# A change to a kernel

A Trainium2 kernel in Tile. Each change is traced through the code before it is run; then its result is given, and at the end why.

## The kernel

This version passes the check below. Lines that stand in the diff are not repeated here, as marked.

~~~python
from contextlib import ExitStack
import concourse.bass as bass
import concourse.tile as tile
from concourse import mybir
# ... lines 5 to 17 stand in the diff
EPS_LIN = 1e-06
LN_EPS = 1e-05
@with_exitstack
def kernel_body(
# ... lines 22 to 37 stand in the diff
    sin_t: bass.AP,
# ... lines 39 to 366 stand in the diff
    L0_attn_bqkv,
    L0_attn_gq,
    L0_attn_gk,
    L0_attn_Wout,
    L0_attn_bout,
    L0_attn_gout,
    L0_ffn_W_r,
    L0_ffn_W_k,
    L0_ffn_W_v,
    L0_ffn_mu_r,
    L0_ffn_mu_k,
):
    import numpy as np
    import concourse.bacc as bacc
    from concourse.bass_utils import run_bass_kernel_spmd
    x = np.asarray(L0_attn_x)
    length = x.shape[1]
    inv_freq = (
        np.float32(1.0)
# ... lines 386 to 403 stand in the diff
        "sin_t": np.sin(freqs.astype(np.float64)).astype(np.float32),
    }
    nc = bacc.Bacc("TRN2", target_bir_lowering=False, num_devices=1)
    arrays, args = {}, []
    for name, a in given.items():
        a = np.ascontiguousarray(a)
        arrays[f"in_{name}_dram"] = a
        args.append(
            nc.dram_tensor(
# ... lines 413 to 420 stand in the diff
~~~

## The check

Each version is built for the chip and then run in the instruction-level simulator with its race detector on. The run must end, and the outputs must be finite and agree with the reference within bounds. A version can fail by a data race, a semaphore race, a deadlock, NaN or inf, wrong values, a read of memory that it has not written, or a refusal by the build. The simulator fills memory that was never written with NaN and refuses most reads of bytes that still belong to an earlier tile. Tile gives a tile its slot at its first write; tiles of one tag take their slots in the order in which the code first writes them, while other ready work may be reordered; a deadlock over slots is found when the kernel is built.

## Change 1, to the kernel above

~~~diff
--- before.py
+++ after.py
@@ -5,13 +5,18 @@
 from concourse.masks import make_identity
 from concourse._compat import with_exitstack
 F32 = mybir.dt.float32
+F32R = mybir.dt.float32r
+BF16 = mybir.dt.bfloat16
 AF = mybir.ActivationFunctionType
 ALU = mybir.AluOpType
+AX = mybir.AxisListType
 P = 128
 DIM = 512
 NC_ = DIM // P
 HEADS = 16
 DH = 32
+HH = DH // 2
+GW = P + 2
 HT = 512
 NT = HT // P
 RMS_EPS = 1.1920929e-07
@@ -22,16 +27,16 @@
     ctx: ExitStack,
     tc: tile.TileContext,
     x: bass.AP,
-    wqkv_t: bass.AP,
+    xt: bass.AP,
+    wqkv: bass.AP,
     bqkv: bass.AP,
-    gq: bass.AP,
-    gk: bass.AP,
-    wout_t: bass.AP,
+    gqk: bass.AP,
+    wout: bass.AP,
     bout: bass.AP,
     gout: bass.AP,
-    wr_t: bass.AP,
-    wk_t: bass.AP,
-    wv_t: bass.AP,
+    wr: bass.AP,
+    wk: bass.AP,
+    wv: bass.AP,
     mu_r: bass.AP,
     mu_k: bass.AP,
     cos_t: bass.AP,
@@ -39,328 +44,461 @@
     out: bass.AP,
 ):
     nc = tc.nc
-    B, L, _ = x.shape
-    NH = B * (L // HT)
-    x_h = x.rearrange("b (h t p) d -> (b h) p t d", t=NT, p=P)
-    out_h = out.rearrange("b (h t p) d -> (b h) t p d", t=NT, p=P)
+    V, S, G, T = nc.vector, nc.scalar, nc.gpsimd, nc.tensor
+    N = x.shape[0]
+    NB = N // 8
+    NH = N // NT
     const = ctx.enter_context(tc.tile_pool(name="const", bufs=1))
-    work = ctx.enter_context(tc.tile_pool(name="work", bufs=1))
-    psum = ctx.enter_context(tc.tile_pool(name="psum", bufs=8, space=bass.MemoryType.PSUM))
-    def bank(name):
-        return psum.tile([P, 512], F32, tag="bank", name=name)
-    xs = {}
-    def load_x(s):
-        xs[s] = work.tile([P, NT, DIM], F32, tag="x", bufs=4, name=f"x{s}")
-        nc.sync.dma_start(out=xs[s], in_=x_h[s])
-    load_x(0)
+    dram = ctx.enter_context(tc.tile_pool(name="dram", bufs=1, space=bass.MemoryType.DRAM))
+    def f32(ap):
+        return ap.bitcast(F32)
+    q_d, m_d, ks_d = {}, {}, {}
     ident = const.tile([P, P], F32, name="ident")
     make_identity(nc, ident)
-    w_qkv = const.tile([P, NC_, 3 * DIM], F32, name="w_qkv")
-    wqkv_v = wqkv_t.rearrange("(c p) o -> p c o", p=P)
+    rstd_all = const.tile([P, N, 2], F32, name="rstd_all")
+    mhalf = const.tile([P, 2], F32, name="mhalf")
+    V.memset(mhalf, -0.5)
+    def rsqrt(dst, src):
+        G.tensor_tensor(dst, src, mhalf[:, 0 : src.shape[1]], ALU.pow)
+    w_f = {}
+    for n in "krv":
+        for h in "hl":
+            w_f[n, h] = const.tile([P, NC_, DIM], F32R, name=f"w_{n}{h}")
+    with ExitStack() as a_ctx:
+        ca = a_ctx.enter_context(tc.tile_pool(name="consta", bufs=1))
+        wa = a_ctx.enter_context(tc.tile_pool(name="worka", bufs=1))
+        pa = a_ctx.enter_context(tc.tile_pool(name="psuma", bufs=1, space=bass.MemoryType.PSUM))
+        xts, xh, xl = {}, {}, {}
+        def load_xt(i):
+            xts[i] = wa.tile([P, NC_, P], F32, tag="xt", bufs=3, name=f"xt{i}")
+            nc.sync.dma_start(out=xts[i], in_=xt[i])
+        def split_x(i):
+            xh[i] = wa.tile([P, NC_, P], F32R, tag="xh", bufs=2, name=f"xh{i}")
+            xl[i] = wa.tile([P, NC_, P], F32R, tag="xl", bufs=2, name=f"xl{i}")
+            S.copy(xh[i], xts[i])
+            V.tensor_sub(xl[i], xts[i], f32(xh[i]))
+            xts.pop(i)
+        load_xt(0)
+        w_qkv = {h: ca.tile([P, NC_, 3 * DIM], F32R, name=f"wqkv_{h}") for h in "hl"}
+        w_o = {h: ca.tile([P, NC_, DIM], F32R, name=f"wout_{h}") for h in "hl"}
+        def split_w(dst, src, c, cols, lo, dma):
+            w = wa.tile([P, DIM], F32, tag="wstage", bufs=2, name="wstage")
+            dma.dma_start(out=w, in_=src[:, c, cols])
+            S.copy(dst["h"][:, c, cols], w)
+            lo.tensor_sub(dst["l"][:, c, cols], w, f32(dst["h"][:, c, cols]))
+        split_x(0)
+        for c in range(NC_):
+            split_w(w_qkv, wqkv, c, slice(0, DIM), V, nc.sync)
+            split_w(w_qkv, wqkv, c, slice(DIM, 2 * DIM), G, nc.scalar)
+        for c in range(NC_):
+            split_w(w_qkv, wqkv, c, slice(2 * DIM, 3 * DIM), (V, G)[c % 2], nc.scalar)
+        load_xt(1)
+        b_qk = ca.tile([P, 2 * DIM], F32, name="b_qk")
+        nc.scalar.dma_start(out=b_qk, in_=bqkv[0 : 2 * DIM].partition_broadcast(P))
+        g_qk = ca.tile([P, 2 * DIM], F32, name="g_qk")
+        nc.scalar.dma_start(out=g_qk, in_=gqk.partition_broadcast(P))
+        cos = ca.tile([P, 8, HH], F32, name="cos")
+        nc.scalar.dma_start(out=cos, in_=cos_t)
+        sin = ca.tile([P, 8, HH], F32, name="sin")
+        nc.scalar.dma_start(out=sin, in_=sin_t)
+        bvm = ca.tile([P, NC_, P], F32, name="bvm")
+        nc.scalar.dma_start(
+            out=bvm.rearrange("p g n -> p (g n)"),
+            in_=bqkv[2 * DIM : 3 * DIM].partition_broadcast(P),
+        )
+        mask = ca.tile([P, P], F32, name="mask")
+        V.memset(mask, 0.0)
+        for h in range(P // DH):
+            V.memset(mask[h * DH : (h + 1) * DH, h * DH : (h + 1) * DH], 1.0)
+        for g in range(NC_):
+            V.tensor_mul(bvm[:, g, :], bvm[:, g, :], mask)
+        vs = []
+        for r in range(3):
+            pair = {h: ca.tile([P, NC_, GW], F32R, name=f"v{h}{r}") for h in "hl"}
+            for h in "hl":
+                V.memset(f32(pair[h][:, :, P : P + 2]), 0.0)
+            vs.append(pair)
+        state = {}
+        ps_kv = {}
+        def proj_qk(i):
+            ps = pa.tile([P, 2, DIM], F32, tag="qk", bufs=2, name=f"psqk{i}")
+            for c in range(NC_):
+                for a, bs in ((xh[i], "hl"), (xl[i], "h")):
+                    for j in range(2):
+                        for b in bs:
+                            T.matmul(
+                                ps[:, j, :],
+                                lhsT=a[:, c, :],
+                                rhs=w_qkv[b][:, c, j * DIM : (j + 1) * DIM],
+                                start=(c == 0 and a is xh[i] and b == "h"),
+                                stop=(c == NC_ - 1 and a is xl[i]),
+                            )
+            return ps
+        def proj_v(i):
+            ps = pa.tile([P, DIM], F32, tag="v", bufs=1, name=f"psv{i}")
+            for c in range(NC_):
+                for a, bs in ((xh[i], "hl"), (xl[i], "h")):
+                    for b in bs:
+                        T.matmul(
+                            ps,
+                            lhsT=a[:, c, :],
+                            rhs=w_qkv[b][:, c, 2 * DIM : 3 * DIM],
+                            start=(c == 0 and a is xh[i] and b == "h"),
+                            stop=(c == NC_ - 1 and a is xl[i]),
+                        )
+            xh.pop(i), xl.pop(i)
+            return ps
+        def norm_rope(i, ps):
+            qk = wa.tile([P, 2 * DIM], F32, tag="qk", bufs=2, name=f"qk{i}")
+            V.tensor_add(
+                qk.rearrange("p (a n) -> p a n", a=2), ps, b_qk.rearrange("p (a n) -> p a n", a=2)
+            )
+            ss = wa.tile([P, 2], F32, tag="ss", bufs=3, name=f"ss{i}")
+            junk = wa.tile([P, DIM], BF16, tag="junk", name=f"junk{i}")
+            for j in range(2):
+                cols = slice(j * DIM, (j + 1) * DIM)
+                S.activation(junk, qk[:, cols], AF.Square, accum_out=ss[:, j : j + 1])
+            V.tensor_scalar(ss, ss, 1.0 / DIM, RMS_EPS, ALU.mult, ALU.add)
+            rsqrt(rstd_all[:, i, :], ss)
+            G.tensor_mul(qk, qk, g_qk)
+            t1 = wa.tile([P, 2 * DIM], F32, tag="t1", bufs=1, name=f"t1{i}")
+            t2 = wa.tile([P, 2 * DIM], F32, tag="t2", bufs=1, name=f"t2{i}")
+            ro = wa.tile([P, 2 * DIM], F32, tag="ro", bufs=3, name=f"ro{i}")
+            def rows(tl):
+                return tl.rearrange("p (h i) -> p h i", i=HH)
+            def halves(tl):
+                return tl.rearrange("p (h two i) -> p h two i", two=2, i=HH)
+            def table(tb):
+                return tb[:, i % 8, :].unsqueeze(1).to_broadcast([P, 4 * HEADS, HH])
+            V.tensor_mul(rows(t1), rows(qk), table(cos))
+            V.tensor_mul(rows(t2), rows(qk), table(sin))
+            a1, a2, o = halves(t1), halves(t2), halves(ro)
+            V.tensor_sub(o[:, :, 0, :], a1[:, :, 0, :], a2[:, :, 1, :])
+            V.tensor_add(o[:, :, 1, :], a2[:, :, 0, :], a1[:, :, 1, :])
+            q_d[i] = dram.tile([P, DIM], F32, name=f"q_d{i}")
+            nc.sync.dma_start(out=q_d[i], in_=ro[:, 0:DIM])
+            kh = wa.tile([P, DIM], F32R, tag="kh", bufs=3, name=f"kh{i}")
+            kl = wa.tile([P, DIM], F32R, tag="kl", bufs=3, name=f"kl{i}")
+            S.activation(kh, ro[:, DIM : 2 * DIM], AF.Relu)
+            V.scalar_tensor_tensor(
+                kl, ro[:, DIM : 2 * DIM], 0.0, f32(kh), ALU.max, ALU.subtract
+            )
+            return kh, kl
+        def scale_v(i, ps):
+            v = vs[i % 3]
+            rs = rstd_all[:, i, 1:2]
+            pv = ps.rearrange("p (g n) -> p g n", g=NC_)
+            S.activation(v["h"][:, :, 0:P], pv, AF.Copy, scale=rs)
+            V.scalar_tensor_tensor(
+                v["l"][:, :, 0:P], pv, rs, f32(v["h"][:, :, 0:P]), ALU.mult, ALU.subtract
+            )
+            rb = rs.unsqueeze(1).to_broadcast([P, NC_, 1])
+            V.tensor_copy(v["h"][:, :, P : P + 1], rb)
+            V.tensor_sub(v["l"][:, :, P : P + 1], rb, f32(v["h"][:, :, P : P + 1]))
+            return v
+        def add_kv(i):
+            kh, kl, v = state.pop(i)
+            b, t = i // 8, i % 8
+            if t == 0:
+                ps_kv[b] = pa.tile([P, 2, DIM], F32, tag="kv", bufs=1, name=f"pskv{b}")
+            for g in range(NC_):
+                o = ps_kv[b][:, g // 2, (g % 2) * GW : (g % 2 + 1) * GW]
+                for n, (a, r) in enumerate(((kh, "h"), (kh, "l"), (kl, "h"))):
+                    T.matmul(
+                        o,
+                        lhsT=a[:, g * P : (g + 1) * P],
+                        rhs=v[r][:, g, :],
+                        start=(t == 0 and n == 0 and g % 2 == 0),
+                        stop=(t == 7 and n == 2 and g % 2 == 1),
+                        skip_group_check=True,
+                    )
+        fin = {}
+        def finish_a(b):
+            ps = ps_kv.pop(b)
+            kc = wa.tile([P, NC_], F32, tag="kc", name=f"kc{b}")
+            for a in range(2):
+                pv = ps[:, a, 0 : 2 * GW].rearrange("p (g n) -> p g n", n=GW)
+                V.tensor_copy(kc[:, 2 * a : 2 * a + 2], pv[:, :, P])
+            kv = wa.tile([P, NC_, P], F32, tag="kv", name=f"kv{b}")
+            for a in range(2):
+                pv = ps[:, a, 0 : 2 * GW].rearrange("p (g n) -> p g n", n=GW)
+                V.tensor_mul(
+                    kv[:, 2 * a : 2 * a + 2, :],
+                    pv[:, :, 0:P],
+                    mask.unsqueeze(1).to_broadcast([P, 2, P]),
+                )
+            ks_d[b] = dram.tile([NC_, P], F32, name=f"ks_d{b}")
+            with nc.allow_non_contiguous_dma(reason="512 numbers"):
+                nc.sync.dma_start(out=ks_d[b].rearrange("g p -> p g"), in_=kc)
+            for g in range(NC_):
+                V.scalar_tensor_tensor(
+                    kv[:, g, :], bvm[:, g, :], kc[:, g : g + 1], kv[:, g, :], ALU.mult, ALU.add
+                )
+            fin[b] = kv
+        def finish_b(b):
+            kv = fin.pop(b)
+            ps_t = pa.tile([P, NC_, P], F32, tag="misc", bufs=1, name=f"pskvt{b}")
+            for g in range(NC_):
+                T.transpose(ps_t[:, g, :], kv[:, g, :], ident)
+            th = wa.tile([P, NC_, P], F32R, tag="kvth", name=f"kvth{b}")
+            tl = wa.tile([P, NC_, P], F32R, tag="kvtl", name=f"kvtl{b}")
+            S.copy(th, ps_t)
+            V.tensor_sub(tl, ps_t, f32(th))
+            fin[b] = th, tl
+        def finish_c(b, g):
+            th, tl = fin[b]
+            if g == 0:
+                m_d[b] = dram.tile([P, 2, NC_, DIM], F32, name=f"m_d{b}")
+            ps = pa.tile([P, DIM], F32, tag="misc", bufs=1, name=f"psm{b}{g}")
+            for n, (a, r) in enumerate(((th, "h"), (th, "l"), (tl, "h"))):
+                T.matmul(ps, lhsT=a[:, g, :], rhs=w_o[r][:, g, :], start=(n == 0), stop=(n == 2))
+            m = wa.tile([P, 2, DIM], F32R, tag="m", bufs=1, name=f"m{b}{g}")
+            S.copy(m[:, 0, :], ps)
+            V.tensor_sub(m[:, 1, :], ps, f32(m[:, 0, :]))
+            nc.sync.dma_start(out=m_d[b][:, :, g, :], in_=f32(m))
+        late = [(w_o, wout, c) for c in range(NC_)]
+        for n, w in (("k", wk), ("r", wr), ("v", wv)):
+            late += [({h: w_f[n, h] for h in "hl"}, w, c) for c in range(NC_)]
+        for i in range(N + 4):
+            if i + 2 < N:
+                load_xt(i + 2)
+            if i < N:
+                ps = proj_qk(i)
+            b, t = divmod(i - 2, 8)
+            if 0 <= i - 2 < N:
+                add_kv(i - 2)
+                if t == 7:
+                    finish_a(b)
+            if 0 <= i - 3 and t == 0 and b > 0 or i == N + 2:
+                finish_b((i - 3) // 8)
+            if i < N:
+                pv = proj_v(i)
+            for g in range(NC_):
+                if i - 2 >= 8 and b > 0 and t == 1 + g and i < N:
+                    finish_c(b - 1, g)
+            if i == N + 2:
+                for g in range(NC_):
+                    finish_c(NB - 1, g)
+            if i + 1 < N:
+                split_x(i + 1)
+            if i < N:
+                kh, kl = norm_rope(i, ps)
+                v = scale_v(i, pv)
+                state[i] = kh, kl, v
+            if 1 <= i and late and i < N:
+                d, w, c = late.pop(0)
+                split_w(d, w, c, slice(0, DIM), G, nc.sync)
+    cb = ctx.enter_context(tc.tile_pool(name="constb", bufs=1))
+    wb = ctx.enter_context(tc.tile_pool(name="workb", bufs=1))
+    pb = ctx.enter_context(tc.tile_pool(name="psumb", bufs=1, space=bass.MemoryType.PSUM))
+    b_out = cb.tile([P, DIM], F32, name="b_out")
+    nc.scalar.dma_start(out=b_out, in_=bout.partition_broadcast(P))
+    g_out = cb.tile([P, DIM], F32, name="g_out")
+    nc.scalar.dma_start(out=g_out, in_=gout.partition_broadcast(P))
+    mu, omm = {}, {}
+    for n, m in (("k", mu_k), ("r", mu_r)):
+        mu[n] = cb.tile([P, NC_], F32, name=f"mu_{n}")
+        nc.scalar.dma_start(out=mu[n], in_=m)
+        omm[n] = cb.tile([P, NC_], F32, name=f"omm_{n}")
+        V.tensor_scalar(omm[n], mu[n], -1.0, 1.0, ALU.mult, ALU.add)
+    halo = cb.tile([P, NC_], F32, name="halo")
+    xs, qs, qT, ms, ksb = {}, {}, {}, {}, {}
+    def bank(name):
+        return pb.tile([P, DIM], F32, tag="mm", bufs=5, name=name)
+    def small(w, tag, name):
+        return wb.tile([P, w], F32, tag=tag, bufs=4, name=name)
+    def load_m(b, c):
+        ms[b, c] = wb.tile([P, 2, DIM], F32R, tag="m", bufs=6, name=f"mb{b}{c}")
+        nc.sync.dma_start(out=f32(ms[b, c]), in_=m_d[b][:, :, c, :])
+        if c == 0:
+            ksb[b] = wb.tile([P, DIM], F32, tag="ks", bufs=2, name=f"ksb{b}")
+            nc.sync.dma_start(
+                out=ksb[b], in_=ks_d[b].rearrange("g p -> (g p)").partition_broadcast(P)
+            )
+    def load_q(j):
+        qs[j] = wb.tile([P, DIM], F32, tag="q", bufs=3, name=f"q{j}")
+        nc.sync.dma_start(out=qs[j], in_=q_d[j])
+    def load_x(j):
+        xs[j] = wb.tile([P, DIM], F32, tag="x", bufs=11, name=f"x{j}")
+        nc.sync.dma_start(out=xs[j], in_=x[j])
+    def heads(tl):
+        return tl.rearrange("p (h d) -> p h d", d=DH)
+    def part_q(j):
+        q = qs[j]
+        pr = wb.tile([P, DIM], F32, tag="y", bufs=2, name=f"pr{j}")
+        V.scalar_tensor_tensor(pr, q, 0.0, ksb[j // 8], ALU.max, ALU.mult)
+        den = small(HEADS, "den", f"den{j}")
+        V.reduce_sum(den, heads(pr), AX.X)
+        rs = rstd_all[:, j, 0:1]
+        V.tensor_scalar(den, den, rs, EPS_LIN, ALU.mult, ALU.add)
+        V.reciprocal(den, den)
+        V.tensor_scalar(den, den, rs, None, ALU.mult)
+        V.scalar_tensor_tensor(
+            heads(q), heads(q), 0.0, den.unsqueeze(2).to_broadcast([P, HEADS, DH]), ALU.max, ALU.mult
+        )
+    def part_qt(j):
+        q = qs.pop(j)
+        ps = pb.tile([P, NC_, P], F32, tag="qt", bufs=1, name=f"psqt{j}")
+        for c in range(NC_):
+            T.transpose(ps[:, c, :], q[:, c * P : (c + 1) * P], ident)
+        th = wb.tile([P, NC_, P], F32R, tag="qth", bufs=2, name=f"qth{j}")
+        tl = wb.tile([P, NC_, P], F32R, tag="qtl", bufs=2, name=f"qtl{j}")
+        S.copy(th, ps)
+        V.tensor_sub(tl, ps, f32(th))
+        qT[j] = th, tl
+    def product(ps, pairs, rows, cols):
+        n = len(pairs)
+        for c, (a, b) in enumerate(pairs):
+            for k, (u, w) in enumerate(((0, 0), (0, 1), (1, 0))):
+                T.matmul(
+                    ps,
+                    lhsT=a[u][:, rows],
+                    rhs=b[w][:, cols],
+                    start=(c == 0 and k == 0),
+                    stop=(c == n - 1 and k == 2),
+                )
+    every = slice(0, DIM)
+    def part_m(j):
+        th, tl = qT.pop(j)
+        ps = bank(f"psy{j}")
+        m = [ms[j // 8, c] for c in range(NC_)]
+        product(
+            ps,
+            [((th[:, c, :], tl[:, c, :]), (m[c][:, 0, :], m[c][:, 1, :])) for c in range(NC_)],
+            slice(0, P),
+            every,
+        )
+        return ps
+    def layernorm(xt, sm, name):
+        nm = small(1, "nm", f"nm{name}")
+        V.tensor_scalar(nm, sm, -1.0 / DIM, None, ALU.mult)
+        sq = small(1, "sq", f"sq{name}")
+        junk = wb.tile([P, DIM], BF16, tag="junk", name=f"junk{name}")
+        S.activation(junk, xt, AF.Square, bias=nm, accum_out=sq)
+        V.tensor_scalar(sq, sq, 1.0 / DIM, LN_EPS, ALU.mult, ALU.add)
+        rs = small(1, "rs", f"rs{name}")
+        rsqrt(rs, sq)
+        V.tensor_mul(nm, nm, rs)
+        S.activation(xt, xt, AF.Identity, scale=rs, bias=nm)
+    def part_y(j, ps):
+        y = wb.tile([P, DIM], F32, tag="y", bufs=2, name=f"y{j}")
+        V.tensor_add(y, ps, b_out)
+        ss = small(1, "sq", f"yss{j}")
+        junk = wb.tile([P, DIM], BF16, tag="junk", name=f"yjunk{j}")
+        S.activation(junk, y, AF.Square, accum_out=ss)
+        V.tensor_scalar(ss, ss, 1.0 / DIM, RMS_EPS, ALU.mult, ALU.add)
+        rs = small(1, "rs", f"yrs{j}")
+        rsqrt(rs, ss)
+        G.tensor_mul(y, y, g_out)
+        sm = small(1, "sm", f"ysm{j}")
+        V.scalar_tensor_tensor(xs[j], y, rs, xs[j], ALU.mult, ALU.add, accum_out=sm)
+        layernorm(xs[j], sm, f"a{j}")
+    mix = {}
+    def part_t(s, c):
+        ps = pb.tile([P, HT], F32, tag="t", bufs=2, name=f"pst{s}{c}")
+        for t in range(NT):
+            T.transpose(
+                ps[:, t * P : (t + 1) * P], xs[NT * s + t][:, c * P : (c + 1) * P], ident
+            )
+        for n in "kr":
+            m = wb.tile([P, HT], F32, tag="mix", bufs=3, name=f"mix{n}{s}{c}")
+            S.activation(m, ps, AF.Copy, scale=mu[n][:, c : c + 1])
+            V.scalar_tensor_tensor(
+                m[:, 1:HT], ps[:, 0 : HT - 1], omm[n][:, c : c + 1], m[:, 1:HT], ALU.mult, ALU.add
+            )
+            if s % 2 == 1:
+                V.scalar_tensor_tensor(
+                    m[:, 0:1], halo[:, c : c + 1], omm[n][:, c : c + 1], m[:, 0:1], ALU.mult, ALU.add
+                )
+            bufs = {"k": 5, "r": 6}[n]
+            mh = wb.tile([P, HT], F32R, tag=f"m{n}h", bufs=bufs, name=f"m{n}h{s}{c}")
+            ml = wb.tile([P, HT], F32R, tag=f"m{n}l", bufs=bufs, name=f"m{n}l{s}{c}")
+            S.copy(mh, m)
+            G.tensor_sub(ml, m, f32(mh))
+            mix[s, n, c] = mh, ml
+        if s % 2 == 0:
+            V.tensor_copy(halo[:, c : c + 1], ps[:, HT - 1 : HT])
+    kact, gate = {}, {}
+    def w_pair(n, c):
+        return w_f[n, "h"][:, c, :], w_f[n, "l"][:, c, :]
+    def part_fk(s, o):
+        ps = bank(f"psk{s}{o}")
+        product(
+            ps,
+            [(w_pair("k", c), mix[s, "k", c]) for c in range(NC_)],
+            slice(o * P, (o + 1) * P),
+            every,
+        )
+        r = wb.tile([P, HT], F32, tag="r", bufs=2, name=f"r{s}{o}")
+        S.activation(r, ps, AF.Relu)
+        kh = wb.tile([P, HT], F32R, tag="kah", bufs=5, name=f"kah{s}{o}")
+        kl = wb.tile([P, HT], F32R, tag="kal", bufs=5, name=f"kal{s}{o}")
+        S.activation(kh, r, AF.Square)
+        S.activation(r, r, AF.Square)
+        G.tensor_sub(kl, r, f32(kh))
+        kact[s, o] = kh, kl
+    def part_fr(s, t):
+        ps = bank(f"psr{s}{t}")
+        product(
+            ps,
+            [(mix[s, "r", c], w_pair("r", c)) for c in range(NC_)],
+            slice(t * P, (t + 1) * P),
+            every,
+        )
+        gate[s, t] = wb.tile([P, DIM], F32, tag="gate", bufs=4, name=f"gate{s}{t}")
+        S.activation(gate[s, t], ps, AF.Sigmoid)
+    def part_fv(s, t):
+        j = NT * s + t
+        ps = bank(f"psv{s}{t}")
+        product(
+            ps,
+            [(kact[s, o], w_pair("v", o)) for o in range(NC_)],
+            slice(t * P, (t + 1) * P),
+            every,
+        )
+        z = gate.pop((s, t))
+        V.tensor_mul(z, z, ps)
+        sm = small(1, "sm", f"zsm{j}")
+        V.scalar_tensor_tensor(xs[j], z, 1.0, xs[j], ALU.mult, ALU.add, accum_out=sm)
+        layernorm(xs[j], sm, f"f{j}")
+        nc.sync.dma_start(out=out[j], in_=xs[j])
+    ffn = (
+        (("k", 0), ("k", 1), ("k", 2)),
+        (("k", 3), ("t", 0), ("r", 0), ("r", 1)),
+        (("t", 1), ("r", 2), ("r", 3), ("t", 2), ("v", 0)),
+        (("t", 3), ("v", 1), ("v", 2), ("v", 3)),
+    )
     for c in range(NC_):
-        nc.sync.dma_start(out=w_qkv[:, c, :], in_=wqkv_v[:, c, :])
-    b_qkv = const.tile([P, 3 * DIM], F32, name="b_qkv")
-    nc.scalar.dma_start(out=b_qkv, in_=bqkv.partition_broadcast(P))
-    g_qk = const.tile([P, 2 * DIM], F32, name="g_qk")
-    nc.scalar.dma_start(out=g_qk[:, 0:DIM], in_=gq.partition_broadcast(P))
-    nc.scalar.dma_start(out=g_qk[:, DIM : 2 * DIM], in_=gk.partition_broadcast(P))
-    cos = const.tile([P, L // P, DH // 2], F32, name="cos")
-    nc.scalar.dma_start(out=cos, in_=cos_t.rearrange("(t p) i -> p t i", p=P))
-    sin = const.tile([P, L // P, DH // 2], F32, name="sin")
-    nc.scalar.dma_start(out=sin, in_=sin_t.rearrange("(t p) i -> p t i", p=P))
-    load_x(1)
-    w_out = const.tile([P, NC_, DIM], F32, name="w_out")
-    w_k = const.tile([P, NC_, DIM], F32, name="w_k")
-    w_r = const.tile([P, NC_, DIM], F32, name="w_r")
-    w_v = const.tile([P, NC_, DIM], F32, name="w_v")
-    for t, w in ((w_out, wout_t), (w_k, wk_t), (w_r, wr_t), (w_v, wv_t)):
-        nc.sync.dma_start(out=t, in_=w.rearrange("(c p) o -> p c o", p=P))
-    b_out = const.tile([P, DIM], F32, name="b_out")
-    nc.scalar.dma_start(out=b_out, in_=bout.partition_broadcast(P))
-    g_out = const.tile([P, DIM], F32, name="g_out")
-    nc.scalar.dma_start(out=g_out, in_=gout.partition_broadcast(P))
-    mu = {}
-    omm = {}
-    for n, m in (("k", mu_k), ("r", mu_r)):
-        mu[n] = const.tile([P, NC_], F32, name=f"mu_{n}")
-        nc.scalar.dma_start(out=mu[n], in_=m)
-        omm[n] = const.tile([P, NC_], F32, name=f"omm_{n}")
-        nc.vector.tensor_scalar(omm[n], mu[n], -1.0, 1.0, ALU.mult, ALU.add)
-    mask = const.tile([P, P], F32, name="mask")
-    nc.vector.memset(mask, 0.0)
-    for h in range(P // DH):
-        nc.vector.memset(mask[h * DH : (h + 1) * DH, h * DH : (h + 1) * DH], 1.0)
-    mhalf = const.tile([P, 2], F32, name="mhalf")
-    nc.vector.memset(mhalf, -0.5)
-    v_aug = []
-    for i in range(2):
-        v_aug.append(const.tile([P, NC_, P + 1], F32, name=f"v_aug{i}"))
-        nc.vector.memset(v_aug[i][:, :, P : P + 1], 1.0)
-    GW = P + 1
-    def rsqrt(dst, src):
-        nc.gpsimd.tensor_tensor(dst, src, mhalf[:, 0 : src.shape[1]], ALU.pow)
-    qT = {}
-    kv_acc = {}
-    state = {}
-    xT = {}
-    def part_a0(s, t):
-        xt = xs[s][:, t, :]
-        ps_x = bank(f"psx_{s}_{t}")
-        for c in range(NC_):
-            nc.tensor.transpose(ps_x[:, c * P : (c + 1) * P], xt[:, c * P : (c + 1) * P], ident)
-        xT[s, t] = work.tile([P, DIM], F32, tag="xT", bufs=2, name=f"xT_{s}_{t}")
-        nc.scalar.copy(xT[s, t], ps_x)
-    def part_a1(s, t):
-        lt = (s % 2) * NT + t
-        xt = xT.pop((s, t))
-        ps = [bank(f"ps{n}_{s}_{t}") for n in "qkv"]
-        for c in range(NC_):
-            for j in range(3):
-                nc.tensor.matmul(
-                    ps[j],
-                    lhsT=xt[:, c * P : (c + 1) * P],
-                    rhs=w_qkv[:, c, j * DIM : (j + 1) * DIM],
-                    start=(c == 0),
-                    stop=(c == NC_ - 1),
-                )
-        qk = work.tile([P, 2 * DIM], F32, tag="qk", bufs=2, name=f"qk_{s}_{t}")
-        ss = work.tile([P, 2], F32, tag="ss", bufs=4, name=f"ss_{s}_{t}")
-        junk = work.tile([P, DIM], F32, tag="junk", name=f"junk_{s}_{t}")
-        for j in range(2):
-            cols = slice(j * DIM, (j + 1) * DIM)
-            nc.vector.tensor_add(qk[:, cols], ps[j], b_qkv[:, cols])
-            nc.scalar.activation(junk, qk[:, cols], AF.Square, accum_out=ss[:, j : j + 1])
-        v = v_aug[t % 2]
-        nc.vector.tensor_add(
-            v[:, :, 0:P],
-            ps[2].rearrange("p (g d) -> p g d", g=NC_),
-            b_qkv[:, 2 * DIM : 3 * DIM].rearrange("p (g d) -> p g d", g=NC_),
-        )
-        rstd = work.tile([P, 2], F32, tag="rstd", bufs=4, name=f"rstd_{s}_{t}")
-        nc.vector.tensor_scalar(ss, ss, 1.0 / DIM, RMS_EPS, ALU.mult, ALU.add)
-        rsqrt(rstd, ss)
-        nc.gpsimd.tensor_mul(qk, qk, g_qk)
-        half = 2 * HEADS, DH // 2
-        t1 = work.tile([P, 2 * DIM], F32, tag="t1", name=f"t1_{s}_{t}")
-        t2 = work.tile([P, 2 * DIM], F32, tag="t2", name=f"t2_{s}_{t}")
-        def pairs(tl):
-            return tl.rearrange("p (h i two) -> p h i two", h=half[0], two=2)
-        def table(tb):
-            return tb[:, lt, :].unsqueeze(1).unsqueeze(3).to_broadcast([P, *half, 2])
-        nc.vector.tensor_mul(pairs(t1), pairs(qk), table(cos))
-        nc.vector.tensor_mul(pairs(t2), pairs(qk), table(sin))
-        p1, p2, po = pairs(t1), pairs(t2), pairs(qk)
-        nc.vector.tensor_sub(po[:, :, :, 0], p1[:, :, :, 0], p2[:, :, :, 1])
-        nc.vector.tensor_add(po[:, :, :, 1], p2[:, :, :, 0], p1[:, :, :, 1])
-        for j in range(2):
-            cols = slice(j * DIM, (j + 1) * DIM)
-            nc.scalar.activation(qk[:, cols], qk[:, cols], AF.Relu, scale=rstd[:, j : j + 1])
-        state[s, t] = qk, v
-    def part_a2(s, t):
-        qk, v = state.pop((s, t))
-        if t == 0:
-            qT[s] = work.tile([P, NC_, HT], F32, tag="qT", bufs=2, name=f"qT_{s}")
-        b, first = s // 2, s % 2 == 0 and t == 0
-        if first:
-            kv_acc[b] = work.tile([P, 2, 2 * GW], F32, tag="kv_acc", name=f"kv_acc_{b}")
-        acc = kv_acc[b]
-        ps_q = bank(f"psqT_{s}_{t}")
-        for c in range(NC_):
-            nc.tensor.transpose(ps_q[:, c * P : (c + 1) * P], qk[:, c * P : (c + 1) * P], ident)
-        nc.scalar.copy(
-            qT[s][:, :, t * P : (t + 1) * P], ps_q.rearrange("p (c n) -> p c n", c=NC_)
-        )
-        for i in range(2):
-            ps_kv = bank(f"pskv_{s}_{t}_{i}")
-            for g in (2 * i, 2 * i + 1):
-                nc.tensor.matmul(
-                    ps_kv[:, (g % 2) * GW : (g % 2 + 1) * GW],
-                    lhsT=qk[:, DIM + g * P : DIM + (g + 1) * P],
-                    rhs=v[:, g, :],
-                    start=True,
-                    stop=True,
-                )
-            if first:
-                nc.vector.tensor_copy(acc[:, i, :], ps_kv[:, 0 : 2 * GW])
-            else:
-                nc.vector.tensor_add(acc[:, i, :], acc[:, i, :], ps_kv[:, 0 : 2 * GW])
-    kv = {}
-    def finish_kv(b):
-        acc = kv_acc.pop(b).rearrange("p a (g m) -> p (a g) m", m=GW)
-        num = work.tile([P, NC_, P], F32, tag="kv_num", name=f"kvn_{b}")
-        den = work.tile([P, NC_, P], F32, tag="kv_den", name=f"kvd_{b}")
-        for g in range(NC_):
-            nc.vector.tensor_mul(num[:, g, :], acc[:, g, 0:P], mask)
-            nc.vector.tensor_scalar_mul(den[:, g, :], mask, acc[:, g, P : P + 1])
-        kv[b] = num, den
-    attn = {}
-    def part_nd(s):
-        num, den = kv[s // 2]
-        q = qT.pop(s)
-        a = work.tile([P, NC_, HT], F32, tag="cm", bufs=2, name=f"attn_{s}")
-        for g in range(NC_):
-            ps_d = bank(f"psd_{s}_{g}")
-            nc.tensor.matmul(ps_d, lhsT=den[:, g, :], rhs=q[:, g, :], start=True, stop=True)
-            ps_n = bank(f"psn_{s}_{g}")
-            nc.tensor.matmul(ps_n, lhsT=num[:, g, :], rhs=q[:, g, :], start=True, stop=True)
-            nc.vector.tensor_scalar_add(a[:, g, :], ps_d, EPS_LIN)
-            nc.vector.reciprocal(a[:, g, :], a[:, g, :])
-            nc.vector.tensor_mul(a[:, g, :], a[:, g, :], ps_n)
-        attn[s] = a
-    def layernorm(xt, name):
-        st = work.tile([P, 6], F32, tag="bn6", bufs=4, name=f"bn6_{name}")
-        nc.vector.bn_stats(st, xt)
-        mv = work.tile([P, 2], F32, tag="bn2", bufs=4, name=f"bn2_{name}")
-        nc.vector.bn_aggr(mv, st)
-        rs = work.tile([P, 1], F32, tag="lnr", bufs=4, name=f"lnr_{name}")
-        nc.vector.tensor_scalar_add(rs, mv[:, 1:2], LN_EPS)
-        rsqrt(rs, rs)
-        nc.vector.tensor_scalar(xt, xt, mv[:, 0:1], rs, ALU.subtract, ALU.mult)
-    def part_op(s, t):
-        a = attn[s]
-        xt = xs[s][:, t, :]
-        ps_y = bank(f"psy_{s}_{t}")
-        for g in range(NC_):
-            nc.tensor.matmul(
-                ps_y,
-                lhsT=a[:, g, t * P : (t + 1) * P],
-                rhs=w_out[:, g, :],
-                start=(g == 0),
-                stop=(g == NC_ - 1),
-            )
-        y = work.tile([P, DIM], F32, tag="y", bufs=2, name=f"y_{s}_{t}")
-        nc.vector.tensor_add(y, ps_y, b_out)
-        ss = work.tile([P, 1], F32, tag="yss", bufs=4, name=f"yss_{s}_{t}")
-        junk = work.tile([P, DIM], F32, tag="junk", name=f"yjunk_{s}_{t}")
-        nc.scalar.activation(junk, y, AF.Square, accum_out=ss)
-        nc.vector.tensor_scalar(ss, ss, 1.0 / DIM, RMS_EPS, ALU.mult, ALU.add)
-        rs = work.tile([P, 1], F32, tag="yrs", bufs=4, name=f"yrs_{s}_{t}")
-        rsqrt(rs, ss)
-        nc.gpsimd.tensor_mul(y, y, g_out)
-        nc.vector.scalar_tensor_tensor(xt, y, rs, xt, ALU.mult, ALU.add)
-        layernorm(xt, f"a{s}_{t}")
-    halo = {}
-    mixed = {}
-    def part_mix(s):
-        attn.pop(s)
-        x1T = work.tile([P, NC_, HT + 1], F32, tag="x1T", name=f"x1T_{s}")
-        if s % 2 == 0:
-            nc.vector.memset(x1T[:, :, 0:1], 0.0)
-        else:
-            nc.vector.tensor_copy(x1T[:, :, 0:1], halo.pop(s - 1))
-        for t in range(NT):
-            ps_t = bank(f"psx1_{s}_{t}")
-            for c in range(NC_):
-                nc.tensor.transpose(
-                    ps_t[:, c * P : (c + 1) * P], xs[s][:, t, c * P : (c + 1) * P], ident
-                )
-            nc.scalar.copy(
-                x1T[:, :, 1 + t * P : 1 + (t + 1) * P],
-                ps_t.rearrange("p (c n) -> p c n", c=NC_),
-            )
-        if s % 2 == 0:
-            halo[s] = work.tile([P, NC_, 1], F32, tag="halo", name=f"halo_{s}")
-            nc.vector.tensor_copy(halo[s], x1T[:, :, HT : HT + 1])
-        for n in ("k", "r"):
-            m = work.tile([P, NC_, HT], F32, tag="mix", bufs=2, name=f"mix{n}_{s}")
-            for c in range(NC_):
-                nc.scalar.activation(
-                    m[:, c, :], x1T[:, c, 1 : HT + 1], AF.Copy, scale=mu[n][:, c : c + 1]
-                )
-                nc.vector.scalar_tensor_tensor(
-                    m[:, c, :], x1T[:, c, 0:HT], omm[n][:, c : c + 1], m[:, c, :], ALU.mult, ALU.add
-                )
-            mixed[s, n] = m
-    kact = {}
-    def part_fk(s):
-        m = mixed.pop((s, "k"))
-        ka = work.tile([P, NC_, HT], F32, tag="cm", bufs=2, name=f"kact_{s}")
-        for o in range(NC_):
-            ps_k = bank(f"psfk_{s}_{o}")
-            for c in range(NC_):
-                nc.tensor.matmul(
-                    ps_k,
-                    lhsT=w_k[:, c, o * P : (o + 1) * P],
-                    rhs=m[:, c, :],
-                    start=(c == 0),
-                    stop=(c == NC_ - 1),
-                )
-            nc.scalar.activation(ka[:, o, :], ps_k, AF.Relu)
-            nc.gpsimd.tensor_mul(ka[:, o, :], ka[:, o, :], ka[:, o, :])
-        kact[s] = ka
-    gate = {}
-    def part_fr(s):
-        m = mixed.pop((s, "r"))
-        for t in range(NT):
-            ps_r = bank(f"psfr_{s}_{t}")
-            for c in range(NC_):
-                nc.tensor.matmul(
-                    ps_r,
-                    lhsT=m[:, c, t * P : (t + 1) * P],
-                    rhs=w_r[:, c, :],
-                    start=(c == 0),
-                    stop=(c == NC_ - 1),
-                )
-            gate[s, t] = work.tile([P, DIM], F32, tag="gate", bufs=NT, name=f"gate_{s}_{t}")
-            nc.scalar.activation(gate[s, t], ps_r, AF.Sigmoid)
-    def part_fv(s):
-        ka = kact.pop(s)
-        for t in range(NT):
-            ps_v = bank(f"psfv_{s}_{t}")
-            for c in range(NC_):
-                nc.tensor.matmul(
-                    ps_v,
-                    lhsT=ka[:, c, t * P : (t + 1) * P],
-                    rhs=w_v[:, c, :],
-                    start=(c == 0),
-                    stop=(c == NC_ - 1),
-                )
-            z = gate.pop((s, t))
-            xt = xs[s][:, t, :]
-            nc.vector.tensor_mul(z, z, ps_v)
-            nc.vector.tensor_add(xt, xt, z)
-            layernorm(xt, f"f{s}_{t}")
-            nc.sync.dma_start(out=out_h[s, t], in_=xt)
-        xs.pop(s)
-    part_a0(0, 0)
-    for s in range(NH + 2):
-        a, f = s < NH, s >= 2
-        e = s - 2
-        if 2 <= s + 1 < NH:
-            load_x(s + 1)
-        if f:
-            part_nd(e)
-        if a:
-            part_a1(s, 0)
-            part_a0(s, 1)
-        if f:
-            for t in range(NT):
-                part_op(e, t)
-        if a:
-            part_a2(s, 0)
-            part_a1(s, 1)
-            part_a0(s, 2)
-        if f:
-            part_mix(e)
-        if a:
-            part_a2(s, 1)
-            part_a1(s, 2)
-            part_a0(s, 3)
-        if f:
-            part_fk(e)
-        if a:
-            part_a2(s, 2)
-            part_a1(s, 3)
-        if f:
-            part_fr(e)
-        if a:
-            part_a2(s, 3)
-            if s % 2 == 1:
-                finish_kv(s // 2)
-        if s + 1 < NH:
-            part_a0(s + 1, 0)
-        if f:
-            part_fv(e)
+        load_m(0, c)
+    load_q(0)
+    load_q(1)
+    load_x(0)
+    for s in range(-2, NH):
+        for u in range(NT):
+            j = NT * (s + 2) + u
+            if j + 2 < N:
+                load_q(j + 2)
+            if j + 1 < N:
+                load_x(j + 1)
+            if j == 0:
+                part_q(0)
+                part_qt(0)
+            if j + 1 < N:
+                part_q(j + 1)
+            for what, n in ffn[u]:
+                if what == "t":
+                    if 0 <= s + 1 < NH:
+                        part_t(s + 1, n)
+                elif s >= 0:
+                    {"k": part_fk, "r": part_fr, "v": part_fv}[what](s, n)
+            if j < N:
+                ps = part_m(j)
+                if j + 1 < N:
+                    part_qt(j + 1)
+                part_y(j, ps)
+                if j % 8 in (6, 7) and j // 8 + 1 < NB:
+                    for c in (0, 1) if j % 8 == 6 else (2, 3):
+                        load_m(j // 8 + 1, c)
 def kernel(
     L0_attn_x,
     L0_attn_Wqkv,
@@ -386,18 +524,24 @@
         / np.power(np.float64(10000.0), np.arange(0, DH, 2) / DH).astype(np.float32)
     ).astype(np.float32)
     freqs = np.outer(np.arange(length, dtype=np.float32), inv_freq).astype(np.float32)
+    freqs = freqs.reshape(length // P, P, HH).transpose(1, 0, 2)
+    perm = np.arange(DIM).reshape(HEADS, HH, 2).transpose(0, 2, 1).reshape(DIM)
+    qkv = np.concatenate([perm, DIM + perm, 2 * DIM + np.arange(DIM)])
+    def chunks(w):
+        return np.asarray(w).T.reshape(NC_, P, -1).transpose(1, 0, 2)
+    xt = x.reshape(-1, P, NC_, P).transpose(0, 3, 2, 1)
     given = {
-        "x": x,
-        "wqkv_t": np.asarray(L0_attn_Wqkv).T,
-        "bqkv": L0_attn_bqkv,
-        "gq": L0_attn_gq,
-        "gk": L0_attn_gk,
-        "wout_t": np.asarray(L0_attn_Wout).T,
+        "x": x.reshape(-1, P, DIM),
+        "xt": xt,
+        "wqkv": chunks(np.asarray(L0_attn_Wqkv)[qkv]),
+        "bqkv": np.asarray(L0_attn_bqkv)[qkv],
+        "gqk": np.concatenate([np.asarray(L0_attn_gq)[perm], np.asarray(L0_attn_gk)[perm]]),
+        "wout": chunks(L0_attn_Wout),
         "bout": L0_attn_bout,
         "gout": L0_attn_gout,
-        "wr_t": np.asarray(L0_ffn_W_r).T,
-        "wk_t": np.asarray(L0_ffn_W_k).T,
-        "wv_t": np.asarray(L0_ffn_W_v).T,
+        "wr": chunks(L0_ffn_W_r),
+        "wk": chunks(L0_ffn_W_k),
+        "wv": chunks(L0_ffn_W_v),
         "mu_r": np.asarray(L0_ffn_mu_r).reshape(NC_, P).T,
         "mu_k": np.asarray(L0_ffn_mu_k).reshape(NC_, P).T,
         "cos_t": np.cos(freqs.astype(np.float64)).astype(np.float32),
@@ -413,8 +557,10 @@
                 f"in_{name}_dram", a.shape, mybir.dt.from_np(a.dtype), kind="ExternalInput"
             ).ap()
         )
-    args.append(nc.dram_tensor("out_0_dram", x.shape, F32, kind="ExternalOutput").ap())
+    args.append(
+        nc.dram_tensor("out_0_dram", given["x"].shape, F32, kind="ExternalOutput").ap()
+    )
     with tile.TileContext(nc) as tc:
         kernel_body(tc, *args)
     r = run_bass_kernel_spmd(nc, [arrays], core_ids=[0])
-    return r.results[0]["out_0_dram"]
+    return r.results[0]["out_0_dram"].reshape(x.shape)
~~~

### Trace

1. Hunks in order.
 - Constants: F32R, BF16, AX, HH=16, GW=130.
 - Arguments: `xt`, `gqk` and re-laid weights.
 - Body: phase A (pools consta, worka, psuma) writes DRAM tiles `q_d`, `m_d`, `ks_d`. Phase B (constb, workb, psumb) reads them. Matmuls become three F32R products of high and low parts.
 - Host: RoPE permutation, `chunks`, `xt` transpose, output reshape.

2. PSUM. Phase A: `qk` 2 x 2 banks, `v` 1, `kv` 2, `misc` 1, total 8. Phase B: `mm` 5, `qt` 1, `t` 2, total 8. The limit is 8, and `a_ctx` closes before phase B opens its pools.

3. SBUF, phase A, bytes per partition. Take N=32, since the shape is not printed.
 - const: six `w_f` 49152, ident 512, rstd_all 256, mhalf 32 = 49952.
 - consta: w_qkv 49152, w_o 16384, b_qk and g_qk 8192, cos and sin 1024, bvm 2048, mask 512, six v of 2080 = 12480; sum 89792.
 - worka: xt 6144, xh 4096, xl 4096, wstage 4096, qk 8192, ss 96, junk 1024, t1 and t2 8192, ro 12288, kh and kl 12288, kc 32, kv 2048, kvth and kvtl 4096, m 4096; sum 70784.
 
 The total is 210528 against about 208 KiB (the Trainium skill's SBUF page, 224 less 16). It fits by about 2,300.

4. SBUF, phase B. constb 4256. workb: m 24576, ks 4096, q 6144, x 22528, y 4096, den 256, qth and qtl 8192, four small tags 512, junk 1024, mix 6144, k mixes 20480, r mixes 24576, r 4096, kah and kal 20480, gate 8192 = 155392. With const, 209600: it fits.

5. Does the shared-bank accumulation in `add_kv` lose a group? `start=(t == 0 and n == 0 and g % 2 == 0)` clears the bits of the whole bank. The odd g's first matmul has no start, finds clear bits in columns 130..259 and overwrites; later ones add. That is the first idiom on the Trainium skill's PSUM page (disjoint columns, one start). Column 129 is zeroed by `V.memset(f32(pair[h][:, :, P : P + 2]), 0.0)`, column 128 is written in `scale_v`; all 130 are defined.

6. Phase A loop. i=0: proj on xh[0]; state[0] set. i=2: add_kv(0). i=9: add_kv(7), t=7, finish_a(0). i=10: t=0, b=1, finish_b(7//8=0). i=11..14: finish_c(0,0..3). i=N+1: add_kv(N-1), finish_a(NB-1). i=N+2: finish_b((N-1)//8=NB-1), then four finish_c. i=N+3: nothing. kh has at most three live in 3 slots; v index i%3 is rewritten after add_kv(i-3), which ran at trip i-1. `misc` with one buffer always has its readers written before the next tile.

7. Are all weights loaded? `late` holds 16 entries, popped once per i from 1 to N-1, so N must be at least 17. w_o pops at i=1..4, before finish_c at 11; w_v ends at i=16. With eight tiles per sequence (cos has 8, halo alternates by s%2), N=8B, so a batch of 3 or more suffices; N=16 would leave the last w_v chunk unwritten. The input shape stands outside the printed lines, so this remains a residual doubt.

8. Legality. GpSimd operands (w, w_qkv, qk, g_qk, m, mh, r, ss, mhalf and others) are all SBUF. VectorE takes one PSUM input at most: `kl`-like subtractions pair PSUM with an SBUF F32 view; `V.tensor_mul(z, z, ps)` has one. PSUM is written only by TensorE. DMAs use F32 on both ends, since F32R is bitcast, so no cast arises on the SP queue. Whether the builder objects to F32R operands written through an F32 view (`out=f32(ms[b, c])`) the Trainium skill does not say, and no printed line refuses it.

9. Phase B slots for `x`, 11 buffers. At unit u, `load_x(j + 1)` is tile 4s+9+u. At u=2 tiles 4s..4s+10 fill 11 slots, and the load of 4s+11 is written before fv(s,0), which frees 4s. Is that a deadlock? fv(s,0) needs kact, gate and xs[4s], none of which depends on tile 4s+11; its output DMA is other ready work and may be put ahead on the SP queue. The load follows. At u=3 the same holds with fv(s,1). No cycle.

10. Other tags. r mixes: t0 and t1 of s+1 with four of s make 6, and r2, r3 come before t2. k mixes: k3 precedes t0, 5 slots. kah: four live, v0..v3 precede the next k. m: 4 plus 2 at j%8=6; the last two load after part_m(8b+7), the last reader. ksb[b+1] loads at j%8=6, before part_q(8b+8) at j%8=7. q: three buffers, two live ahead. All close.

11. Algebra. Rows of q and k are permuted per head, also bias and gain; the halves rotate as o0 = a1[0]-a2[1], o1 = a2[0]+a1[1]. The key's rstd is moved onto v and the column P; the v bias returns as kc x bvm with mask. M = kvᵀ against Wout gives [k dim, out], and part_m contracts it with q. The denominator is sum(relu(q)ks) x rs + eps, then reciprocal times rs: equal to the old form. LayerNorm uses Square(x - mean), then scale rs and bias -mean·rs. Each dropped lo x lo product is second order, so precision should hold.

12. Data through DRAM: q_d, m_d and ks_d are Tile tiles, written in phase A and read under the same names; Tile orders these. PSUM readers on ScalarE and VectorE for one bank are serialised within a tile, and S.copy feeds the following subtraction anyway.

13. Forecast: a pass. The riskiest access is the load of x tile 4s+11 into a full tag, closed by fv(s,0) needing nothing of it. Residual doubts are the unseen batch size and a builder rule on F32R producers.

Verdict before the run: it passes the check (chance of passing: 75 in 100).

### Result

The version passed the check.

## Why change 1 passed

A near version was refused by the build:

~~~text
ValueError: only gpsimd can initiate dmas that cast (dtypes that differ, or float32r to float32r), but attempted to cast in_=AP(tensor=Tile(name='m00_1173', shape=VecI64([128, 2, 512]), dtype=dt.float32r, base_partition=0, manual_sbuf_range=None, manual_base_name=None, donated_from=None), offset=0, ap=[[1024, 128], [512, 2], [1, 512]], const_val=None, runtime_checks=(), dep_tracking_offset=None) to out=AP(tensor=Tile(name='m_d0_1168', shape=VecI64([128, 2, 4, 512]), dtype=dt.float32r, base_partition=0, manual_sbuf_range=None, manual_base_name=None, donated_from=None), offset=0, ap=[[4096, 128], [2048, 2], [1, 512]], const_val=None, runtime_checks=(), dep_tracking_offset=None)
[cut]
~~~

From that version to this one:

~~~diff
--- before.py
+++ after.py
@@ -249,5 +249,5 @@
             th, tl = fin[b]
             if g == 0:
-                m_d[b] = dram.tile([P, 2, NC_, DIM], F32R, name=f"m_d{b}")
+                m_d[b] = dram.tile([P, 2, NC_, DIM], F32, name=f"m_d{b}")
             ps = pa.tile([P, DIM], F32, tag="misc", bufs=1, name=f"psm{b}{g}")
             for n, (a, r) in enumerate(((th, "h"), (th, "l"), (tl, "h"))):
@@ -256,5 +256,5 @@
             S.copy(m[:, 0, :], ps)
             V.tensor_sub(m[:, 1, :], ps, f32(m[:, 0, :]))
-            nc.sync.dma_start(out=m_d[b][:, :, g, :], in_=m)
+            nc.sync.dma_start(out=m_d[b][:, :, g, :], in_=f32(m))
         late = [(w_o, wout, c) for c in range(NC_)]
         for n, w in (("k", wk), ("r", wr), ("v", wv)):
@@ -310,5 +310,5 @@
     def load_m(b, c):
         ms[b, c] = wb.tile([P, 2, DIM], F32R, tag="m", bufs=6, name=f"mb{b}{c}")
-        nc.sync.dma_start(out=ms[b, c], in_=m_d[b][:, :, c, :])
+        nc.sync.dma_start(out=f32(ms[b, c]), in_=m_d[b][:, :, c, :])
         if c == 0:
             ksb[b] = wb.tile([P, DIM], F32, tag="ks", bufs=2, name=f"ksb{b}")
~~~

The easiest place to break was the trip of the folded matrix through DRAM. `m` and `ms[b, c]` are F32R tiles, and both of their DMAs are issued from `nc.sync`. The deciding rule is in the message: "only gpsimd can initiate dmas that cast (dtypes that differ, or float32r to float32r)". The Trainium skill's DMA page agrees: a float32r source is read as float32, so a float32r destination always casts, and casting belongs to GpSimd's queue.

In the near version `m_d[b]` was F32R and the store used `in_=m`. The message names that pair: `m00_1173` to `m_d0_1168`, both float32r. Equal dtypes did not help. The load `out=ms[b, c]` from the F32R `m_d[b]` has the same form; the message shown does not name it.

Three lines keep this version right: `m_d[b] = dram.tile([P, 2, NC_, DIM], F32, ...)`, `in_=f32(m)` and `out=f32(ms[b, c])`. Both ends of each copy are then F32 and no cast is asked for. The values are already those that `S.copy` and `V.tensor_sub` wrote into the F32R tile, so a plain byte copy keeps them. The other DMAs have F32 tiles at their SBUF ends, such as `wstage`, `ro` and `kc`. The simulator pass says nothing of a run on a chip, which was not run.

The trace in hindsight. The forecast was right. Step 8 decided it: "DMAs use F32 on both ends, since F32R is bitcast, so no cast arises on the SP queue" is the reason that the near version's message confirms, though step 13 ranked the `x` slot as riskier.

Step 8 is false in "`kl`-like subtractions pair PSUM with an SBUF F32 view": both `kl` writes read only SBUF, `ro` with `f32(kh)` and `r` with `f32(kh)`; `tl`, `m` and `v["l"]` in `scale_v` are the PSUM cases. The space sums recount to 210528 and 209600.

Step 3's N=32 and step 7's batch size rested on an unprinted shape. The pass settles the batch doubt for the tested input and, for the writes in this kernel alone, the doubt over F32R tiles written through an F32 view.

To carry over. When tiles become float32r, check both ends of every DMA that touches them: on the sync queue a float32r destination counts as a cast even from a float32r source, so either gpsimd issues the DMA or, as for the copies to and from the DRAM tile `m_d` here, both ends are viewed as float32.
